# A change to a kernel

A Trainium2 kernel in raw Bass. Each change is traced through the code before it is run; then its result is given, and at the end why.

## The inputs

The reference program's inputs, by name, type and shape:

~~~text
x: float32 [4, 512, 256]
ctx_1024: float32 [4, 512, 256]
mask_Bx1x1xS2_if0: int32 [4, 1, 1, 512]
g_xattn: float32 [1]
g_ffn: float32 [1]
L0_xattn_wq: float32 [256, 256]
L0_xattn_bq: float32 [256]
L0_xattn_wk: float32 [256, 256]
L0_xattn_bk: float32 [256]
L0_xattn_wv: float32 [256, 256]
L0_xattn_bv: float32 [256]
L0_xattn_gqw: float32 [512, 1]
L0_xattn_gkw: float32 [512, 1]
L0_xattn_wo: float32 [256, 256]
L0_xattn_bo: float32 [256]
L0_ffn_Wq: float32 [256, 256]
L0_ffn_bq: float32 [256]
L0_ffn_Wk: float32 [256, 256]
L0_ffn_bk: float32 [256]
L0_ffn_Wv: float32 [256, 256]
L0_ffn_bv: float32 [256]
L0_ffn_Wo: float32 [256, 256]
L0_ffn_bo: float32 [256]
L0_ffn_router_w: float32 [256, 1]
L0_ffn_router_b: float32 [1]
L0_ffn_W1: float32 [4, 256, 1024]
L0_ffn_b1: float32 [4, 1024]
L0_ffn_W2: float32 [4, 1024, 256]
L0_ffn_b2: float32 [4, 256]
L0_ffn_ln1_g: float32 [256]
L0_ffn_ln1_b: float32 [256]
L0_ffn_ln2_g: float32 [256]
L0_ffn_ln2_b: float32 [256]
~~~

## The kernel

This version passes the check below. Parts that the changes do not touch are left out, as marked.

~~~python
import numpy as np
import concourse.bass as bass
from concourse import mybir
from contextlib import ExitStack
fp32 = mybir.dt.float32
fp32r = mybir.dt.float32r
int32 = mybir.dt.int32
uint32 = mybir.dt.uint32
ALU = mybir.AluOpType
ACT = mybir.ActivationFunctionType
AX = mybir.AxisListType
def gated_block_kernel(nc, x, ctx, g_xattn, g_ffn, wq, bq, wk, bk, wv, bv, gqw, gkw, wo, bo,
                       Wq, Bq, Wk, Bk, Wv, Bv, Wo, Bo, router_w, router_b, W1, b1, W2, b2,
                       ln1_g, ln1_b, ln2_g, ln2_b, out):
    B, S, D = x.shape
    H = 16
    DH = D // H
    E, _, F = W1.shape
    P = 128
    TT = S // P
    KD = D // P
    NT = B * TT
    NTOK = B * S
    NF = F // P
    EPS = 1e-5
# ... lines 26 to 28 left out
    SLOT = 256
    SA = SLOT // P
    MAXS = NTOK // SLOT + E - 1
    COLS = (MAXS + 1) * SA
    PAD = 2 * NTOK
    qk_dram = nc.dram_tensor("qk_dram", (4, 2, P, S), fp32, kind="Internal").ap()
    m_dram = nc.dram_tensor("m_dram", (2, 32, 4, 32), fp32, kind="Internal").ap()
    x1_dram = nc.dram_tensor("x1_dram", (NTOK, D), fp32, kind="Internal").ap()
    res_dram = nc.dram_tensor("res_dram", (NTOK, D), fp32, kind="Internal").ap()
    xf_dram = nc.dram_tensor("xf_dram", (NTOK, D), fp32, kind="Internal").ap()
    es = ExitStack()
    with es:
        def sb(name, shape, dt=fp32):
            return es.enter_context(nc.sbuf_tensor(name, shape, dt))
# ... lines 43 to 49 left out
        rows_bc = sb("rows_bc", [P, 9, D])
        BO, BO2, BV, G1, B1, RW, G2, B2, GRW = range(9)
        b1_col = sb("b1_col", [P, E * NF])
# ... lines 53 to 60 left out
        t_r = sb("t_r", [P, TT, D])
# ... lines 62 to 75 left out
        mv = [sb(f"mv{l}", [P, TT, 2]) for l in range(3)]
        var_eps = sb("var_eps", [P, TT])
        rstd = [sb(f"rstd{l}", [P, TT]) for l in range(3)]
# ... lines 79 to 81 left out
        keys = sb("keys", [P, NT])
        b2_bc = sb("b2_bc", [P, E, D])
        with ExitStack() as attention:
            def att(name, shape, dt=fp32):
                return attention.enter_context(nc.sbuf_tensor(name, shape, dt))
            W1_sb = att("W1_sb", [P, E * KD, F])
# ... lines 88 to 103 left out
        xin, cin = xc[:, 0:TT, :], xc[:, TT:2 * TT, :]
        xT, cT = xcT[:, 0:KD, :], xcT[:, KD:2 * KD, :]
        oT = oC[:, 0:KD, :]
        W2_sb = [xc, xcT[:, :, :].rearrange("p k (h d) -> p (k h) d", d=D), oC[:, :, :].rearrange("p k (h d) -> p (k h) d", d=D), w_first]
# ... lines 108 to 120 stand in the diff
        slot_x = sb("slot_x", [P, SA, D])
        slot_z = sb("slot_z", [P, SA, D])
# ... lines 123 to 140 stand in the diff
        pv = psum("pv", [P, 512])
        SEMS = {}
        def sems(names):
            return [SEMS.setdefault(n, sem(n)) for n in names.split()]
        x_loaded, c_loaded, w_loaded, W_loaded, gates_loaded = sems("x_loaded c_loaded w_loaded W_loaded gates_loaded")
        pool_ready, stack_ready, v1_ready, consts_ready, gates_ready = sems("pool_ready stack_ready v1_ready consts_ready gates_ready")
        bn_done, ve_done = sems("bn_done ve_done")
        mv_done, rstd_done = sems("mv_done0 mv_done1 mv_done2"), sems("rstd_done0 rstd_done1 rstd_done2")
        rg_done, xg_done, csum_done, g4_done, gk_done, t1_done, o_done, xb_done, x1_done, src_done, res_done = sems(
            "rg_done xg_done csum_done g4_done gk_done t1_done o_done xb_done x1_done src_done res_done")
        xT_full, cT_full, gv_full, Q_full, V_full, Y_full, sT_full, qk_full, v_full, O_full, A_full = sems(
            "xT_full cT_full gv_full Q_full V_full Y_full sT_full qk_full v_full O_full A_full")
        xT_done, cT_done, sT_done, hi_done, lo_done, v_done, max_done, mneg_done, mT_done = sems(
            "xT_done cT_done sT_done hi_done lo_done v_done max_done mneg_done mT_done")
        m_stored, x1_stored, res_stored, xf_stored, r_loaded = sems("m_stored x1_stored res_stored xf_stored r_loaded")
        m_loaded, qk_stored, stack_loaded = sems("m_loaded0 m_loaded1"), sems("qk_stored0 qk_stored1 qk_stored2 qk_stored3"), sems("stack0 stack1 stack2 stack3")
        sc_full, exp_done, pv_done, av_done, rec_done, an_done, aT_done = sems("sc_full exp_done pv_done av_done rec_done an_done aT_done")
# ... lines 158 to 174 stand in the diff
            return m // 16, m // 8 % 2, m // 2 % 4, 1 - m % 2
        def rows_of(c, n):
            return slice(64 * c, 64 * c + n)
# ... lines 178 to 187 left out
        VECTOR = {-103: (("x", 0),), -101: (("x", 1),), -100: (("x", 2),), -98: (("x", 3), ("x", TT)),
                  -93: (("scale", 0),), -92: (("scale", 1),), -91: (("scale", 2), ("scale", 3)), -88: (("cT", 0),), -86: (("cT", 1),), -81: (("gv", 0),),
                  -79: (("Q", 0),), -76: (("V", 0),), -73: (("Q", 1),), -71: (("V", 1),), -65: (("Y", 0),), -64: (("x1", 0),), -62: (("x1", 1),),
                  -63: (("Y", 1),), -61: (("x1", 2),), -60: (("x1", 3), ("x1", TT)), -56: (("src", 0), ("src", 1)), -54: (("src", 2), ("src", 3)),
                  -43: (("q", 0),), -40: (("q", 1),), -38: (("k", 0),), -35: (("k", 1),), -33: (("v", 0),), -31: (("v", 1),),
                  75: (("O", 0),), 76: (("r", 0),), 77: (("O", 1),), 78: (("r", 1),), 79: (("r", 2),), 80: (("r", 3), ("r", TT)),
                  81: (("dot", 0),), 83: (("dot", 1),), 86: (("dot", 2),), 96: (("dot", 3),), 111: (("xn", 0), ("xn", 1)), 113: (("xn", 2), ("xn", 3))}
        VECTOR.update({16 * g + 18 + i: ((part, g),) for g in range(G) for i, part in ((0, "av"), (1, "rec")) + (((4, "aT"),) if g % 2 else ())})
# ... lines 196 to 204 stand in the diff
        OVER = 7
        FIRST_PART = [("cT", 0), ("cT", 1), ("xT", 0), ("xT", 1), ("gv", 0), ("Q", 0), ("V", 0), ("Q", 1), ("V", 1), ("Y", 0), ("Y", 1)]
        LEAD = FIRST_PART + [("sT", 0), ("sT", 1), ("q", 0), ("q", 1), ("k", 0), ("k", 1), ("v", 0), ("v", 1)]
        def at(table, u):
            return [(b, table[u - b * UNITS]) for b in range(B) if u - b * UNITS in table and (b > 0 or u >= -8)]
        def side_bank(task, i):
            return 1 if task in ("gv", "V") else 0 if task == "Q" else i % 2
        def wait(eng, s, value):
            if isinstance(value, int) and value <= 0:
                return
            eng.wait_ge(s, value)
# ... lines 216 to 220 left out
        def sp_program(sp):
# ... lines 222 to 271 left out
            for t in range(2):
                for hh in range(HG):
                    for gg in range(2):
# ... lines 275 to 277 left out
                        sp.dma_start(w_sb["Wo"][r:r + DH, t, :], Wo[h * DH:(h + 1) * DH, :]).then_inc(W_loaded, 16)
            load_batch(1)
            for side_of, js in (("q", (0, 1)), ("k", (2, 3))):
                for j in js:
                    store_qk(0, j)
                sp.wait_ge(stack_ready, 1)
                load_stack(0, 0, side_of)
# ... lines 285 to 291 stand in the diff
                                 (Q_full, B * 2), (V_full, B * 2), (Y_full, B * 2)):
                        sp.wait_ge(s, v)
# ... lines 294 to 300 stand in the diff
                        load_batch(b)
                    elif what == "store":
                        store_qk(b, i)
                    elif what == "stack":
                        if b > 0:
                            load_stack(b, i)
                    elif what == "maxima":
                        move_maxima(b, i)
                if u in FIRST_LAYERS:
# ... lines 310 to 315 stand in the diff
            pool.wait_ge(pool_ready, 2)
            nc.gpsimd.affine_select(out=ident[:, :], in_=ident[:, :], compare_op=ALU.not_equal, fill=1.0,
                                    base=0, pattern=[[-1, P]], channel_multiplier=1).then_inc(pool_ready, 1)
            steps = [0]
            def rsqrt(b, l):
                steps[0] += 1
                pool.wait_ge(mv_done[l], b * TT + TT)
                nc.gpsimd.tensor_scalar(var_eps[:, :], mv[l][:, :, 1], EPS, None, ALU.add).then_inc(ve_done, 1)
                pool.wait_ge(ve_done, steps[0])
                nc.gpsimd.tensor_tensor(rstd[l][:, :], var_eps[:, :], mhalf[:, :], ALU.pow).then_inc(rstd_done[l], 1)
# ... lines 326 to 328 left out
            def scale(b):
                rsqrt(b, 0)
                nc.gpsimd.tensor_tensor(rg[:, :], rstd[0][:, :], gqw_col[:, :], ALU.mult).then_inc(rg_done, 1)
            def bias(b):
                pool.wait_ge(xg_done, b * TT + TT)
                if b == 0:
                    pool.wait_ge(consts_ready, CONSTS)
                for t in range(TT):
# ... lines 337 to 342 stand in the diff
                for t in range(TT):
                    nc.gpsimd.tensor_tensor(t_a[:, t, :], t_a[:, t, :], rows_bc[:, BO2, :], ALU.add).then_inc(res_done, 1)
                pool.wait_ge(res_done, b * TT + TT)
                pool.dma_start(token_rows(res_dram, b), t_a[:, :, :]).then_inc(res_stored, 16)
                if b == 0:
                    load_residual(0)
            def load_residual(b):
                pool.wait_ge(res_stored, b * 16 + 16)
                pool.dma_start(t_r[:, :, :], token_rows(res_dram, b)).then_inc(r_loaded, 16)
# ... lines 352 to 354 left out
            def ffn_input(b):
                for t in range(TT):
                    pool.wait_ge(xn_done, b * TT + t + 1)
                    nc.gpsimd.tensor_tensor(t_r[:, t, :], t_r[:, t, :], rows_bc[:, G1, :], ALU.mult).then_inc(xfm_done, 1)
                for t in range(TT):
                    pool.wait_ge(xfm_done, b * TT + t + 1)
                    nc.gpsimd.tensor_tensor(t_r[:, t, :], t_r[:, t, :], rows_bc[:, B1, :], ALU.add).then_inc(xf_done, 1)
                pool.wait_ge(xf_done, b * TT + TT)
                pool.dma_start(token_rows(xf_dram, b), t_r[:, :, :]).then_inc(xf_stored, 16)
                if b < B - 1:
                    pool.wait_ge(xf_stored, b * 16 + 16)
                    load_residual(b + 1)
            nc.gpsimd.memset(KS[:, :, :].bitcast(fp32), 1.0).then_inc(stack_ready, 1)
            pool.wait_ge(stack_ready, 1)
            pool.wait_ge(gates_loaded, 48)
            pool.wait_ge(pool_ready, 3)
# ... lines 371 to 387 stand in the diff
                nc.gpsimd.tensor_tensor(an[:, :, g % 2, :], av_v[:, :, 0:DH], rec[:, :].unsqueeze(2).broadcast_to([P, S // 32, DH]), ALU.mult).then_inc(an_done, 1)
            for u in range(BEGIN, END + OVER):
                for b, what in at(GPSIMD, u):
                    if what[0] == "an":
                        normalised(b, what[1])
                    if what == "ln0":
                        scale(b)
                    elif what == "bias":
# ... lines 396 to 411 stand in the diff
            nc.scalar.activation(tg[:, :], gates[:, :], ACT.Tanh).then_inc(gates_ready, 1)
            def side_work(task, i, b):
                bank = side[side_bank(task, i)]
                if task == "xT":
                    act.wait_ge(xT_full, b * 2 + i + 1)
                    nc.scalar.activation(xT[:, i, :], bank[:, :], ACT.Identity, accum_out=xsum[:, i:i + 1]).then_inc(xT_done, 1)
                elif task == "cT":
                    act.wait_ge(cT_full, b * 2 + i + 1)
                    nc.scalar.activation(cT[:, i, :], bank[:, :], ACT.Identity).then_inc(cT_done, 1)
                elif task == "sT":
                    act.wait_ge(sT_full, b * 2 + i + 1)
                    nc.scalar.activation(srcT[:, i, :], bank[:, :], ACT.Identity).then_inc(sT_done, 1)
                elif task in "qk":
                    j = i + 2 * (task == "k")
                    act.wait_ge(qk_full, b * 4 + j + 1)
                    wait(act, qk_stored[j], b * 16)
                    nc.scalar.activation(HL[:, j, 0, :], bank[:, :], ACT.Identity, bias=cols[:, 3 + j // 2, i:i + 1]).then_inc(hi_done, 1)
# ... lines 429 to 442 left out
        def dve_program(dve):
# ... lines 444 to 583 left out
            for task, i in LEAD:
# ... lines 585 to 589 left out
                if (task, i) == ("Y", 1):
                    for t in range(TT + 1):
                        side_work("x1", t, 0)
                    for t in range(TT):
                        side_work("src", t, 0)
            for u in range(BEGIN, END + OVER):
                if 0 <= u + AHEAD < END:
                    row_maximum(u + AHEAD)
# ... lines 598 to 608 stand in the diff
            before_side = [None, None]
            def transposes(bank, src, c, full):
                for t in range(TT):
                    last = nc.tensor.transpose(bank[:, t * P:(t + 1) * P], src[:, t, c * P:(c + 1) * P], ident[:, :])
                last.then_inc(full, 1)
            def features_out(bank, w, c, src, k, full):
                last = nc.tensor.matmul(bank[:, :], w[:, k, c * P:(c + 1) * P], src[:, k, :], start=(k == 0), stop=(k == KD - 1))
                if k == KD - 1:
                    last.then_inc(full, 1)
            def tokens_out(bank, w, j, src, tt, full):
                t = 2 * j + tt
                for k in range(KD):
                    last = nc.tensor.matmul(bank[:, tt * D:(tt + 1) * D], src[:, k, t * P:(t + 1) * P], w[:, k, :], start=(k == 0), stop=(k == KD - 1))
                if tt == 1:
                    last.then_inc(full, 1)
            def side_work(task, i, half, b):
                bank = side[side_bank(task, i)]
                if half == 0:
                    if before_side[side_bank(task, i)]:
                        wait(pe, *before_side[side_bank(task, i)])
                    before_side[side_bank(task, i)] = release(task, i, b)
                if task == "xT":
                    pe.wait_ge(xg_done, b * TT + TT)
                    transposes(bank, t_a, i, xT_full)
                elif task == "cT":
                    pe.wait_ge(c_loaded, b * 16 + 16)
                    transposes(bank, cin, i, cT_full)
                elif task == "gv":
                    pe.wait_ge(xT_done, b * 2 + 2)
                    pe.wait_ge(csum_done, b * 2 + 2)
                    for a, (w, s) in enumerate((("wq", xsum), ("wk", csum))):
                        for c in range(KD):
                            for k in range(KD):
                                last = nc.tensor.matmul(bank[:, a * KD + c:a * KD + c + 1], w_sb[w][:, k, c * P:(c + 1) * P], s[:, k:k + 1], start=(k == 0), stop=(k == KD - 1))
                    last.then_inc(gv_full, 1)
                elif task == "Q":
                    features_out(bank, w_sb["wq"], i, xT, half, Q_full)
                elif task == "V":
                    features_out(bank, w_sb["wv"], i, cT, half, V_full)
                elif task == "Y":
                    pe.wait_ge(o_done, b * 2 + 2)
                    tokens_out(bank, w_sb["wo"], i, oT, half, Y_full)
                elif task == "sT":
                    pe.wait_ge(src_done, b * TT + TT)
                    transposes(bank, t_a, i, sT_full)
                elif task in "qk":
                    pe.wait_ge(sT_done, b * 2 + 2)
                    features_out(bank, w_sb["W" + task], i, srcT, half, qk_full)
                elif task == "v":
                    tokens_out(bank, w_sb["Wv"], i, srcT, half, v_full)
                elif task == "O":
                    pe.wait_ge(aT_done, b * 2 + 2)
                    tokens_out(bank, w_sb["Wo"], i, aT, half, O_full)
# ... lines 662 to 675 left out
            def weighted_values(r):
# ... lines 677 to 682 left out
                for hh in range(HG):
                    pair, c = pair_of(g % G, hh)
                    last = nc.tensor.matmul(pv[32 * hh:32 * hh + 32, :], V1[b % 2][:, kc, 8 * c + pair, :],
# ... lines 686 to 697 left out
            for u in range(BEGIN, END + OVER):
# ... lines 699 to 707 left out
                for b, (task, i, half) in at(BLOCKS, u):
                    side_work(task, i, half, b)
            for i in range(2):
                for half in range(2):
                    side_work("O", i, half, B - 1)
            tail_pe(pe)
        hid_bank = [bank[:, 0:SLOT] for bank in (sc[0], sc[1], amax[2], side[1])]
        PARTS = ((0, 0), (1, 0), (0, 1))
# ... lines 716 to 751 stand in the diff
                pool.sem_inc(pool_passed, 1)
                for a in range(SA):
                    nc.gpsimd.indirect_dma_start(out_rows, bass.IndirectOffsetOnAxis(ap=ids_now[:, a:a + 1], axis=0), slot_z[:, a, :], None,
                                                 bounds_check=NTOK - 1, oob_is_err=False).then_inc(out_stored, 16)
            def sent(n):
                pool.wait_ge(out_stored, (n + 1) * 16 * SA)
# ... lines 758 to 768 stand in the diff
                    pool.wait_ge(xb_ready, i + 2)
                    pool.sem_inc(pool_passed, 1)
# ... lines 771 to 776 stand in the diff
                    send(i)
                    load_rows(slot_x1, x1_dram, load_now, slot_x1_loaded)
                    sent(i)
# ... lines 780 to 794 stand in the diff
            act.wait_ge(ends_ready, 1)
            act.sem_inc(hid_done, 4)
            def x_high(n):
                act.wait_ge(slot_T, n + 1)
                nc.scalar.activation(slot_xT[:, 0, :, :].rearrange("p k n -> p (k n)"), side[0][:, :], ACT.Identity).then_inc(slot_xh, 1)
            x_high(0)
            for e, first, end in expert_slots(act):
                with act.Fori(first, end) as i:
                    for f in range(NF):
# ... lines 804 to 810 stand in the diff
            dve.wait_ge(dot_done, B * (TT + 2))
            dve.wait_ge(bn_done, B * 3 * TT)
            step = [0]
            def link(ins):
                step[0] += 1
                ins.then_inc(route_step, 1)
                dve.wait_ge(route_step, step[0])
# ... lines 818 to 865 stand in the diff
                nc.vector.tensor_tensor(slot_xT[:, 1, :, :].rearrange("p k n -> p (k n)"), side[0][:, :], slot_xT[:, 0, :, :].bitcast(fp32).rearrange("p k n -> p (k n)"), ALU.subtract).then_inc(slot_xT_done, 1)
# ... lines 867 to 889 stand in the diff
                    nc.vector.tensor_scalar(slot_z[:, a, :], slot_z[:, a, :], mv[0][:, a, 0:1], rstd[0][:, a:a + 1], ALU.subtract, ALU.mult).then_inc(z_step, 1)
# ... lines 891 to 923 stand in the diff
            pe.wait_ge(ends_ready, 1)
            pe.sem_inc(y_full, 1)
            def transpose_x(n):
                pe.wait_ge(slot_x_loaded, (n + 1) * 16 * SA)
                for k in range(KD):
                    for a in range(SA):
                        last = nc.tensor.transpose(side[0][:, k * SLOT + a * P:k * SLOT + (a + 1) * P], slot_x[:, a, k * P:(k + 1) * P], ident[:, :])
                last.then_inc(slot_T, 1)
            def up(e, i, f):
# ... lines 933 to 940 stand in the diff
                if f == 0:
# ... lines 942 to 955 stand in the diff
                        up(e, i, f)
                        if f >= 4:
                            down(e, i, f - 4)
                    transpose_x(i + 1)
                    for f in range(NF - 4, NF):
                        down(e, i, f)
            pe.wait_ge(slot_free, end + 2)
            pe.wait_ge(slot_x_loaded, (end + 1) * 16 * SA)
# ... lines 964 to 998 left out
~~~

## The check

Each version is built for the chip and then run in the instruction-level simulator with its race detector on. The run must end, and the outputs must be finite and agree with the reference within bounds. A version can fail by a data race, a semaphore race, a deadlock, NaN or inf, wrong values, a read of memory that it has not written, or a refusal by the build. The simulator fills memory that was never written with NaN and refuses most reads of bytes that still belong to an earlier tile.

## Change 1, to the kernel above

~~~diff
--- before.py
+++ after.py
@@ -108,13 +108,16 @@
         hid = t_a[:, :, :].rearrange("p t d -> p (t d)").rearrange("p (r f n) -> p r f n", r=2, f=2)
         W1_lo = sb("W1_lo", [P, E * KD, F], fp32r)
         W2_lo = sb("W2_lo", [P, E * NF, D], fp32r)
-        W1_hi = sb("W1_hi", [P, E * KD, F], fp32r)
-        hid_lo, hid_hi = sb("hid_lo", [P, NF, SLOT], fp32r), sb("hid_hi", [P, NF, SLOT], fp32r)
+        W1_hi = [sb(f"W1_hi{e}", [P, KD, F], fp32r) for e in range(1, E)]
+        hid_hi, hid_lo = sb("hid_hi", [P, NF, SLOT], fp32r), sb("hid_lo", [P, NF, SLOT], fp32r)
         lo_hot = hid_hi[:, :, :].rearrange("p f n -> p (f n)").rearrange("p (t n) -> p t n", n=P)
+        W1_hi.insert(0, sb("W1_hi0", [P, KD, F], fp32r))
         slot_xT = sb("slot_xT", [P, 2, KD, SLOT], fp32r)
-        W2_hi = sb("W2_hi", [P, E * NF, D], fp32r)
+        W2_hi = [sb(f"W2_hi{e}", [P, NF, D], fp32r) for e in range(E)]
         before = sb("before", [P, P])
         ones = sb("ones", [P, P])
+        expert_id = sb("expert_id", [P, E])
+        not_first = sb("not_first", [P, E, NT])
         thresholds = sb("thresholds", [P, NTOK // SLOT])
         lo_is, hi_is = sb("lo_is", [P, P]), sb("hi_is", [P, COLS])
         token_id = sb("token_id", [P, NT])
@@ -123,18 +126,17 @@
         slot_xb = sb("slot_xb", [P, SA, D])
         slot_x1 = sb("slot_x1", [P, SA, D])
         hi_hot = sb("hi_hot", [P, 2, NT, COLS], fp32r)
-        lo_f, hi_f = sb("lo_f", [P, NT]), sb("hi_f", [P, NT])
-        ids_f, load_f = sb("ids_f", [P, COLS]), sb("load_f", [P, COLS])
+        hi_f = sb("hi_f", [P, NT])
         ids, load_ids = sb("ids", [P, COLS], int32), sb("load_ids", [P, COLS], int32)
         ids_now, load_now, load_next_ids = sb("ids_now", [P, SA], int32), sb("load_now", [P, SA], int32), sb("load_next_ids", [P, SA], int32)
         r_int, r_int2 = sb("r_int", [P, NT], int32), sb("r_int2", [P, NT], int32)
-        r_f = sb("r_f", [P, 4, NT])
+        r_f = sb("r_f", [P, NT])
         onehot, upto, place = sb("onehot", [P, E, NT]), sb("upto", [P, E, NT]), sb("place", [P, E, NT])
-        counts = sb("counts", [P, 2, E, NT])
         n_over = sb("n_over", [P, E, NTOK // SLOT])
         n_slots, ends, base = sb("n_slots", [P, E]), sb("ends", [P, E]), sb("base", [P, E])
         ends_i = sb("ends_i", [P, E], int32)
-        pos_f, pos_i = sb("pos_f", [P, NT]), sb("pos_i", [P, NT], int32)
+        pos_f = sb("pos_f", [P, NT])
+        pos_i, lo_i = sb("pos_i", [P, NT], int32), sb("lo_i", [P, NT], int32)
         out_rows = out.rearrange("b s d -> (b s) d")
         amax = [psum(f"amax{i}", [P, 512]) for i in range(3)]
         sc, side = [[psum(f"{n}{i}", [P, 512]) for i in range(2)] for n in ("sc", "side")]
@@ -158,17 +160,18 @@
         r_done, dot_done, xn_done, xfm_done, xf_done, keys_ready = sems("r_done dot_done xn_done xfm_done xf_done keys_ready")
         w2_loaded, route_step, onehot_done, counts_full, ends_ready, tok_id = sems(
             "w2_loaded route_step onehot_done counts_full ends_ready tok_id")
-        slot_x_loaded, slot_x1_loaded, slot_ids, slot_free, xb_ready, x1_ready, slot_out, out_stored, slot_T, slot_xh, slot_xT_done = sems(
-            "slot_x_loaded slot_x1_loaded slot_ids slot_free xb_ready x1_ready slot_out out_stored slot_T slot_xh slot_xT_done")
+        slot_x_loaded, slot_x1_loaded, slot_ids, slot_free, xb_ready, slot_out, out_stored, slot_T, slot_xh, slot_xT_done = sems(
+            "slot_x_loaded slot_x1_loaded slot_ids slot_free xb_ready slot_out out_stored slot_T slot_xh slot_xT_done")
         hot_done, ids_full, ids_ready = sems("hot_done ids_full ids_ready")
-        hid_full, hid_done, hid_high, hid_split, slot_mv, slot_ve, slot_rstd, z_step, y_full, y_free, w_high, w_split_dve, w_split_pool, x0_ready = sems(
-            "hid_full hid_done hid_high hid_split slot_mv slot_ve slot_rstd z_step y_full y_free w_high w_split_dve w_split_pool x0_ready")
+        hid_full, hid_done, hid_split, slot_mv, slot_ve, slot_rstd, z_step, y_full, y_free, w_high, w_split_dve, x0_ready, w_early, xg1_done, x1b_done, early_split, xf_last, ids0_ready = sems(
+            "hid_full hid_done hid_split slot_mv slot_ve slot_rstd z_step y_full y_free w_high w_split_dve x0_ready w_early xg1_done x1b_done early_split xf_last ids0_ready")
         av_v = av[:, :].rearrange("p (n d) -> p n d", d=32)
-        pool_passed, = sems("pool_passed")
+        pool_passed, dve_passed = sems("pool_passed dve_passed")
         W_LOADS, W_LOADS2 = 2 + 5 + 8 + 1 + 4, 3 + 16
         CONSTS = 12
-        POOL_CONSTS = 4
-        W2_LOADS = E * KD + 2 * E + 2
+        POOL_CONSTS = 6
+        EARLY_LOADS, W2_LOADS = KD + 2 * 2, (E - 1) * KD + 2 * (E - 2) + 2
+        TOK_CONSTS = 6
         def pair_of(g, hh):
             return 2 * g + hh // 2, hh % 2
         def maximum_of(m):
@@ -196,9 +199,11 @@
         QUEUE = {-117: ("load", 0), -42: ("store", 0), -39: ("store", 1), -37: ("store", 2), -34: ("store", 3),
                  -31: ("stack", 0), -22: ("stack", 1), -10: ("stack", 2), 2: ("stack", 3)}
         QUEUE.update({16 * g - 8: ("maxima", g) for g in range(G)})
-        GPSIMD = {-98: "ln0", -90: "bias", -59: "ln1", -47: "residual", 80: "ln2", 113: "xf"}
+        GPSIMD = {-98: "ln0", -90: "bias", -59: "ln1", -53: "x1", -47: "residual", 80: "ln2", 113: "xf"}
         GPSIMD.update({16 * g + 20: ("an", g) for g in range(G)})
         FIRST_LAYERS = {14 + 14 * i: i for i in range(E * KD)}
+        EARLY = [(w, part) for w in (0, 1, 3) for part in range(2)]
+        SPLITS = {202 + 4 * i: i for i in range(2 * 3)}
         SECOND_LAYERS = {144 + 10 * i: i for i in range(2 * E)}
         BEGIN = -54
         END = B * UNITS
@@ -285,7 +290,7 @@
             for g in range(1, G):
                 load_stack(0, g)
             def load_first(e, k):
-                sp.dma_start(W1_sb[:, e * KD + k, :], W1[e, k * P:(k + 1) * P, :]).then_inc(w2_loaded, 16)
+                sp.dma_start(W1_sb[:, e * KD + k, :], W1[e, k * P:(k + 1) * P, :]).then_inc(w_early if e < 1 else w2_loaded, 16)
             def load_second(e, half):
                 if e == 0 and half == 0:
                     for s, v in ((x1_stored, B * 16), (src_done, B * TT), (cT_full, B * 2), (t1_done, B * 2), (csum_done, B * 2),
@@ -294,7 +299,7 @@
                     sp.dma_start(b1_col[:, :], b1.rearrange("e (f p) -> p (e f)", p=P), allow_slow_non_contiguous=True).then_inc(w2_loaded, 16)
                     sp.dma_start(b2_bc[:, :, :], b2.partition_broadcast(P)).then_inc(w2_loaded, 16)
                 n = NF // 2
-                sp.dma_start(W2_sb[e][:, half * n:(half + 1) * n, :], W2[e, half * n * P:(half + 1) * n * P, :].rearrange("(k p) d -> p k d", p=P)).then_inc(w2_loaded, 16)
+                sp.dma_start(W2_sb[e][:, half * n:(half + 1) * n, :], W2[e, half * n * P:(half + 1) * n * P, :].rearrange("(k p) d -> p k d", p=P)).then_inc(w_early if e < 2 else w2_loaded, 16)
             for u in range(BEGIN, END):
                 for b, (what, i) in at(QUEUE, u):
                     if what == "load" and b > 1:
@@ -310,6 +315,8 @@
                     load_first(FIRST_LAYERS[u] // KD, FIRST_LAYERS[u] % KD)
                 if u in SECOND_LAYERS:
                     load_second(SECOND_LAYERS[u] // 2, SECOND_LAYERS[u] % 2)
+            sp.wait_ge(xf_done, B * TT)
+            sp.dma_start(xf_dram[(B - 1) * S:B * S, :].rearrange("(t p) d -> p t d", p=P), t_r[:, :, :]).then_inc(xf_last, 16)
         def pool_program(pool):
             nc.gpsimd.memset(ident[:, :], 0.0).then_inc(pool_ready, 1)
             nc.gpsimd.memset(mhalf[:, :], -0.5).then_inc(pool_ready, 1)
@@ -337,6 +344,11 @@
                     nc.gpsimd.tensor_tensor(xin[:, t, :], xin[:, t, :], rows_bc[:, BO, :], ALU.add).then_inc(xb_done, 1)
             def src_scale(b):
                 rsqrt(b, 1)
+            def store_x1(b):
+                for t in range(TT):
+                    pool.wait_ge(src_done, b * TT + t + 1)
+                    nc.gpsimd.tensor_tensor(xin[:, t, :], xin[:, t, :], rows_bc[:, B2, :], ALU.add).then_inc(x1b_done, 1)
+                pool.wait_ge(x1b_done, b * TT + TT)
                 pool.dma_start(token_rows(x1_dram, b), xin[:, :, :]).then_inc(x1_stored, 16)
             def residual(b):
                 pool.wait_ge(sT_full, b * 2 + 2)
@@ -371,17 +383,31 @@
             scale(0)
             bias(0)
             src_scale(0)
+            store_x1(0)
             residual(0)
+            def split_early(w, part):
+                n = (KD, NF)[w % 2] // 2
+                whole, high, low = [t[:, part * n:(part + 1) * n, :] for t in expert_weights(w)]
+                if (w, part) == EARLY[0][:2]:
+                    pool.wait_ge(w_early, EARLY_LOADS * 16)
+                    pool.wait_ge(pv_done, (B - 1) * 16)
+                    for j in range(4):
+                        pool.wait_ge(qk_stored[j], B * 16)
+                nc.gpsimd.tensor_copy(high, whole).then_inc(early_split, 1)
+                pool.wait_ge(early_split, 2 * EARLY.index((w, part)) + 1)
+                nc.gpsimd.tensor_tensor(low, whole, high.bitcast(fp32), ALU.subtract).then_inc(early_split, 1)
             def routing_constants():
-                pool.wait_ge(pv_done, B * 16)
+                pool.wait_ge(sc_full, END)
                 for t, pattern, base_id, per_row in ((thresholds, [[SLOT, NTOK // SLOT]], 0, 0), (lo_is, [[1, P]], 0, 0),
-                                                     (hi_is, [[P, COLS]], 0, 0), (token_id, [[P, NT]], -PAD, 1)):
+                                                     (hi_is, [[P, COLS]], 0, 0), (token_id, [[P, NT]], -PAD, 1), (expert_id, [[1, E]], 0, 0)):
                     nc.gpsimd.iota(t[:, :], pattern, base=base_id, channel_multiplier=per_row, allow_small_or_imprecise_dtypes=True).then_inc(tok_id, 1)
                 nc.gpsimd.memset(ones[:, :], 1.0).then_inc(pool_ready, 1)
+                nc.gpsimd.memset(before[:, :], 0.0).then_inc(pool_ready, 1)
+                nc.gpsimd.memset(not_first[:, :, :], 1.0).then_inc(pool_ready, 1)
                 pool.wait_ge(pool_ready, POOL_CONSTS)
-                nc.gpsimd.affine_select(out=before[:, :], in_=ones[:, :], compare_op=ALU.is_gt, fill=0.0,
+                nc.gpsimd.memset(not_first[:, :, 0], 0.0).then_inc(pool_ready, 1)
+                nc.gpsimd.affine_select(out=before[:, :], in_=before[:, :], compare_op=ALU.is_gt, fill=-1.0,
                                         base=0, pattern=[[1, P]], channel_multiplier=-1).then_inc(tok_id, 1)
-                pool.wait_ge(tok_id, 5)
             def normalised(b, g):
                 pool.wait_ge(rec_done, b * G + g + 1)
                 wait(pool, aT_done, b * 2 + g // 2)
@@ -396,16 +422,18 @@
                         bias(b)
                     elif what == "ln1":
                         src_scale(b)
+                    elif what == "x1":
+                        store_x1(b)
                     elif what == "residual":
                         residual(b)
                     elif what == "ln2":
                         ffn_scale(b)
                     elif what == "xf":
                         ffn_input(b)
+                if u in SPLITS:
+                    split_early(*EARLY[SPLITS[u]])
             routing_constants()
-            split_weights(pool, nc.gpsimd, w_split_pool, (2,))
             ffn_scale(B - 1)
-            ffn_input(B - 1)
             tail_pool(pool)
         def act_program(act):
             act.wait_ge(gates_loaded, 48)
@@ -598,11 +626,13 @@
                 for b, tasks in at(VECTOR, u):
                     for task, i in tasks:
                         side_work(task, i, b)
-            split_weights(dve, nc.vector, w_split_dve, (0, 1))
+            split_weights(dve, nc.vector, w_split_dve, (2,))
             side_work("O", 0, B - 1)
+            side_work("r", 0, B - 1)
+            side_work("r", 1, B - 1)
             side_work("O", 1, B - 1)
-            for task, n in (("r", TT + 1), ("dot", TT), ("xn", TT)):
-                for t in range(n):
+            for task, tiles in (("r", range(2, TT + 1)), ("dot", range(TT))):
+                for t in tiles:
                     side_work(task, t, B - 1)
             tail_dve(dve)
         def pe_program(pe):
@@ -716,36 +746,36 @@
         def expert_weights(w):
             e = w // 2
             if w % 2 == 0:
-                return [t[:, e * KD:(e + 1) * KD, :] for t in (W1_sb, W1_hi, W1_lo)]
-            return [W2_sb[e][:, :, :]] + [t[:, e * NF:(e + 1) * NF, :] for t in (W2_hi, W2_lo)]
+                return [W1_sb[:, e * KD:(e + 1) * KD, :], W1_hi[e][:, :, :], W1_lo[:, e * KD:(e + 1) * KD, :]]
+            return [W2_sb[e][:, :, :], W2_hi[e][:, :, :], W2_lo[:, e * NF:(e + 1) * NF, :]]
         def expert_slots(eng):
             first = 0
             for e in range(E):
                 end = eng.value_load(ends_i[0:1, e:e + 1], min_val=e + 1, max_val=MAXS - (E - 1 - e))
                 yield e, first, end
                 first = end
+        LATE = (2, 4, 5, 6, 7)
         def split_weights(eng, ops, done, which):
             for w in which:
                 whole, high, low = expert_weights(w)
-                eng.wait_ge(w_high, w + 1)
+                eng.wait_ge(w_high, LATE.index(w) + 1)
                 ops.tensor_tensor(low, whole, high.bitcast(fp32), ALU.subtract).then_inc(done, 1)
         def tail_pool(pool):
             def load_rows(to, dram, at, s):
                 for a in range(SA):
                     nc.gpsimd.indirect_dma_start(to[:, a, :], None, dram, bass.IndirectOffsetOnAxis(ap=at[:, a:a + 1], axis=0)).then_inc(s, 16)
-            split_weights(pool, nc.gpsimd, w_split_pool, (3, 4))
+            nc.gpsimd.iota(ids_now[:, :], [[0, SA]], base=PAD, channel_multiplier=0).then_inc(ids0_ready, 1)
             pool.wait_ge(x1_stored, B * 16)
-            pool.wait_ge(xf_stored, B * 16)
+            pool.wait_ge(xf_stored, (B - 1) * 16)
+            pool.wait_ge(xf_last, 16)
             pool.wait_ge(ids_ready, 2)
             load_rows(slot_x, xf_dram, load_ids, slot_x_loaded)
-            nc.gpsimd.iota(ids_now[:, :], [[0, SA]], base=PAD, channel_multiplier=0).then_inc(xb_ready, 1)
-            nc.gpsimd.memset(slot_x1[:, :, :], 0.0).then_inc(x1_ready, 1)
+            load_rows(slot_x1, x1_dram, load_ids, slot_x1_loaded)
             pool.sem_inc(slot_free, 1)
+            pool.wait_ge(ids0_ready, 1)
             def finish(n):
-                pool.wait_ge(slot_mv, n * SA + SA)
+                pool.wait_ge(slot_ve, n + 1)
                 pool.sem_inc(pool_passed, 1)
-                nc.gpsimd.tensor_scalar(var_eps[:, 0:SA], mv[0][:, 0:SA, 1], EPS, None, ALU.add).then_inc(slot_ve, 1)
-                pool.wait_ge(slot_ve, n + 1)
                 nc.gpsimd.tensor_tensor(rstd[0][:, 0:SA], var_eps[:, 0:SA], mhalf[:, 0:SA], ALU.pow).then_inc(slot_rstd, 1)
             def send(n):
                 pool.wait_ge(slot_out, n * SA + SA)
@@ -758,11 +788,6 @@
                 pool.sem_inc(slot_free, 1)
             for e, first, end in expert_slots(pool):
                 with pool.Fori(first, end) as i:
-                    finish(i)
-                    pool.wait_ge(y_free, i + 1)
-                    pool.sem_inc(pool_passed, 1)
-                    pool.wait_ge(slot_x_loaded, (i + 1) * 16 * SA)
-                    nc.gpsimd.tensor_tensor(slot_xb[:, :, :], slot_x[:, :, :], b2_bc[:, e:e + 1, :].broadcast_to([P, SA, D]), ALU.add).then_inc(xb_ready, 1)
                     nc.gpsimd.tensor_copy(load_next_ids[:, :], load_ids[:, bass.ds(i * SA + SA, SA)]).then_inc(slot_ids, 1)
                     pool.wait_ge(slot_ids, i * 3 + 1)
                     pool.sem_inc(pool_passed, 1)
@@ -771,6 +796,9 @@
                     pool.wait_ge(slot_T, i + 1)
                     pool.sem_inc(pool_passed, 1)
                     load_rows(slot_x, xf_dram, load_next_ids, slot_x_loaded)
+                    finish(i)
+                    pool.wait_ge(slot_x1_loaded, i * (16 * SA) + 16 * SA)
+                    pool.sem_inc(pool_passed, 1)
                     nc.gpsimd.tensor_copy(load_now[:, :], load_ids[:, bass.ds(i * SA, SA)]).then_inc(slot_ids, 1)
                     pool.wait_ge(slot_ids, i * 3 + 2)
                     pool.sem_inc(pool_passed, 1)
@@ -780,15 +808,13 @@
                     nc.gpsimd.tensor_copy(ids_now[:, :], ids[:, bass.ds(i * SA, SA)]).then_inc(slot_ids, 1)
                     pool.wait_ge(slot_ids, i * 3 + 3)
                     pool.sem_inc(pool_passed, 1)
-                    pool.wait_ge(slot_x1_loaded, (i + 1) * 16 * SA)
-                    nc.gpsimd.tensor_tensor(slot_x1[:, :, :], slot_x1[:, :, :], rows_bc[:, B2:B2 + 1, :].broadcast_to([P, SA, D]), ALU.add).then_inc(x1_ready, 1)
             finish(end)
             send(end)
             sent(end)
         def tail_act(act):
             act.wait_ge(w2_loaded, W2_LOADS * 16)
             act.wait_ge(pv_done, B * 16)
-            for w in range(2 * E):
+            for w in LATE:
                 whole, high, low = expert_weights(w)
                 nc.scalar.activation(high, whole, ACT.Identity).then_inc(w_high, 1)
             act.wait_ge(res_stored, B * 16)
@@ -804,7 +830,9 @@
                         q = f // 2
                         act.wait_ge(hid_full, i * NF + f + 1)
                         act.wait_ge(hid_split, i * (NF // 2) + q + 1)
-                        nc.scalar.activation(hid[:, q % 2, f % 2, :], hid_bank[f % 4], ACT.Relu, bias=b1_col[:, e * NF + f:e * NF + f + 1]).then_inc(hid_done, 1)
+                        bias = b1_col[:, e * NF + f:e * NF + f + 1]
+                        nc.scalar.activation(hid[:, q % 2, f % 2, :], hid_bank[f % 4], ACT.Relu, bias=bias)
+                        nc.scalar.activation(hid_hi[:, f, :], hid_bank[f % 4], ACT.Relu, bias=bias).then_inc(hid_done, 1)
                     x_high(i + 1)
         def tail_dve(dve):
             dve.wait_ge(keys_ready, B)
@@ -818,48 +846,50 @@
             link(nc.vector.scalar_tensor_tensor(keys[:, :], means[:, :], gsum[:, 2:3], dots[:, :], ALU.mult, ALU.subtract))
             link(nc.vector.scalar_tensor_tensor(keys[:, :], keys[:, :], -1.0, rstds[:, :], ALU.mult, ALU.mult))
             link(nc.vector.tensor_scalar(keys[:, :], keys[:, :], gsum[:, 3:4], None, ALU.add))
-            dve.wait_ge(tok_id, 5)
+            dve.wait_ge(tok_id, TOK_CONSTS)
+            dve.wait_ge(pool_ready, POOL_CONSTS + 1)
             link(nc.vector.tensor_copy(r_int[:, :], keys[:, :]))
-            link(nc.vector.tensor_copy(r_f[:, 0, :], r_int[:, :]))
-            link(nc.vector.tensor_tensor(r_f[:, 1, :], r_f[:, 0, :], keys[:, :], ALU.is_gt))
-            link(nc.vector.tensor_tensor(r_f[:, 2, :], r_f[:, 0, :], r_f[:, 1, :], ALU.subtract))
-            link(nc.vector.tensor_copy(r_int[:, :], r_f[:, 2, :]))
-            link(nc.vector.tensor_scalar(r_int2[:, :], r_int[:, :], E - 1, None, ALU.bitwise_and))
-            link(nc.vector.tensor_copy(r_f[:, 3, :], r_int2[:, :]))
-            for e in range(E):
-                nc.vector.tensor_scalar(onehot[:, e, :], r_f[:, 3, :], float(e), None, ALU.is_equal).then_inc(onehot_done, 1)
+            link(nc.vector.tensor_tensor(r_f[:, :], r_int[:, :], keys[:, :], ALU.is_gt))
+            link(nc.vector.tensor_tensor(r_int2[:, :], r_int[:, :], r_f[:, :], ALU.subtract))
+            link(nc.vector.tensor_scalar(r_int[:, :], r_int2[:, :], E - 1, None, ALU.bitwise_and))
+            nc.vector.tensor_tensor(onehot[:, :, :], r_int[:, :].unsqueeze(1).broadcast_to([P, E, NT]), expert_id[:, :].unsqueeze(2).broadcast_to([P, E, NT]), ALU.is_equal).then_inc(onehot_done, 1)
+            for t in range(TT):
+                nc.vector.scalar_tensor_tensor(t_r[:, t, :], t_r[:, t, :], mv[2][:, t, 0:1], rows_bc[:, G1, :], ALU.subtract, ALU.mult).then_inc(xg1_done, 1)
             dve.wait_ge(counts_full, 1)
-            link(nc.vector.tensor_copy(counts[:, :, :, :].rearrange("p a e t -> p (a e t)"), pv[:, 0:2 * E * NT]))
-            for e in range(E):
-                link(nc.vector.tensor_tensor_scan(upto[:, e, :], ones[:, 0:NT], counts[:, 1, e, :], 0.0, ALU.mult, ALU.add))
-            for e in range(E):
-                link(nc.vector.tensor_scalar(n_over[:, e, :], thresholds[:, :], upto[:, e, NT - 1:NT], None, ALU.is_lt))
+            count = pv[:, E * NT:2 * E * NT].rearrange("p (e t) -> p e t", e=E)
+            link(nc.vector.tensor_tensor_scan(upto[:, :, :].rearrange("p e t -> p (e t)"), not_first[:, :, :].rearrange("p e t -> p (e t)"), pv[:, E * NT:2 * E * NT], 0.0, ALU.mult, ALU.add))
+            link(nc.vector.tensor_tensor(n_over[:, :, :], thresholds[:, :].unsqueeze(1).broadcast_to([P, E, NTOK // SLOT]), upto[:, :, NT - 1:NT].broadcast_to([P, E, NTOK // SLOT]), ALU.is_lt))
             link(nc.vector.reduce_sum(n_slots[:, :], n_over[:, :, :], AX.X))
             link(nc.vector.tensor_scalar(n_slots[:, :], n_slots[:, :], 1.0, None, ALU.max))
             link(nc.vector.tensor_tensor_scan(ends[:, :], ones[:, 0:E], n_slots[:, :], 0.0, ALU.mult, ALU.add))
             nc.vector.tensor_copy(ends_i[:, :], ends[:, :]).then_inc(ends_ready, 1)
+            nc.vector.tensor_tensor(place[:, :, :], upto[:, :, :], pv[:, 0:E * NT].rearrange("p (e t) -> p e t", e=E), ALU.add).then_inc(route_step, 1)
+            step[0] += 1
             link(nc.vector.tensor_tensor(base[:, :], ends[:, :], n_slots[:, :], ALU.subtract))
-            link(nc.vector.tensor_scalar(base[:, :], base[:, :], float(SLOT), None, ALU.mult))
-            link(nc.vector.tensor_tensor(place[:, :, :], upto[:, :, :], counts[:, 1, :, :], ALU.subtract))
-            link(nc.vector.tensor_tensor(place[:, :, :], place[:, :, :], counts[:, 0, :, :], ALU.add))
-            link(nc.vector.tensor_tensor(place[:, :, :], place[:, :, :], base[:, :].unsqueeze(2).broadcast_to([P, E, NT]), ALU.add))
+            link(nc.vector.scalar_tensor_tensor(place[:, :, :], base[:, :].unsqueeze(2).broadcast_to([P, E, NT]), float(SLOT), place[:, :, :], ALU.mult, ALU.add))
             link(nc.vector.tensor_tensor(place[:, :, :], place[:, :, :], onehot[:, :, :], ALU.mult))
             link(nc.vector.reduce_sum(pos_f[:, :], place[:, :, :].rearrange("p e t -> p t e"), AX.X))
             link(nc.vector.tensor_copy(pos_i[:, :], pos_f[:, :]))
-            link(nc.vector.tensor_scalar(r_int[:, :], pos_i[:, :], P - 1, None, ALU.bitwise_and))
-            link(nc.vector.tensor_copy(lo_f[:, :], r_int[:, :]))
-            link(nc.vector.tensor_tensor(hi_f[:, :], pos_f[:, :], lo_f[:, :], ALU.subtract))
-            link(nc.vector.tensor_tensor(hi_hot[:, 0, :, :], hi_is[:, :].unsqueeze(1).broadcast_to([P, NT, COLS]), hi_f[:, :].unsqueeze(2).broadcast_to([P, NT, COLS]), ALU.is_equal))
+            link(nc.vector.tensor_scalar(lo_i[:, :], pos_i[:, :], P - 1, None, ALU.bitwise_and))
+            link(nc.vector.tensor_tensor(hi_f[:, :], pos_f[:, :], lo_i[:, :], ALU.subtract))
+            nc.vector.tensor_tensor(hi_hot[:, 0, :, :], hi_is[:, :].unsqueeze(1).broadcast_to([P, NT, COLS]), hi_f[:, :].unsqueeze(2).broadcast_to([P, NT, COLS]), ALU.is_equal).then_inc(hot_done, 1)
+            def low_hot(t):
+                nc.vector.tensor_tensor(lo_hot[:, t:t + 4, :], lo_is[:, :].unsqueeze(1).broadcast_to([P, 4, P]), lo_i[:, t:t + 4].unsqueeze(2).broadcast_to([P, 4, P]), ALU.is_equal).then_inc(hot_done, 1)
+            low_hot(0)
+            dve.wait_ge(hot_done, 1)
             nc.vector.tensor_tensor(hi_hot[:, 1, :, :], hi_hot[:, 0, :, :].bitcast(fp32), token_id[:, :].unsqueeze(2).broadcast_to([P, NT, COLS]), ALU.mult).then_inc(hot_done, 1)
-            nc.vector.tensor_tensor(lo_hot[:, :, :], lo_is[:, :].unsqueeze(1).broadcast_to([P, NT, P]), lo_f[:, :].unsqueeze(2).broadcast_to([P, NT, P]), ALU.is_equal).then_inc(hot_done, 1)
-            split_weights(dve, nc.vector, w_split_dve, (5, 6, 7))
+            dve.wait_ge(rstd_done[2], B)
+            dve.wait_ge(xg1_done, TT)
+            for t in range(TT):
+                nc.vector.scalar_tensor_tensor(t_r[:, t, :], t_r[:, t, :], rstd[2][:, t:t + 1], rows_bc[:, B1, :], ALU.mult, ALU.add).then_inc(xf_done, 1)
+                if t > 0:
+                    low_hot(4 * t)
             dve.wait_ge(ids_full, 1)
-            link(nc.vector.tensor_scalar(ids_f[:, :], pv[:, 0:COLS], float(PAD), None, ALU.add))
-            link(nc.vector.tensor_scalar(load_f[:, :], ids_f[:, :], float(NTOK - 1), None, ALU.min))
-            nc.vector.tensor_copy(load_ids[:, :], load_f[:, :]).then_inc(ids_ready, 1)
-            nc.vector.tensor_copy(ids[:, :], ids_f[:, :]).then_inc(ids_ready, 1)
+            nc.vector.tensor_scalar(load_ids[:, :], pv[:, 0:COLS], float(PAD), float(NTOK - 1), ALU.add, ALU.min).then_inc(ids_ready, 1)
+            nc.vector.tensor_scalar(ids[:, :], pv[:, 0:COLS], float(PAD), None, ALU.add).then_inc(ids_ready, 1)
+            nc.vector.memset(slot_xb[:, :, :], 0.0).then_inc(x0_ready, 1)
+            split_weights(dve, nc.vector, w_split_dve, (4, 5, 6, 7))
             dve.wait_ge(w2_loaded, W2_LOADS * 16)
-            dve.wait_ge(ends_ready, 1)
             dve.sem_inc(hid_split, 2)
             def x_low(n):
                 dve.wait_ge(slot_xh, n + 1)
@@ -867,23 +897,28 @@
             def split_hidden(i, q):
                 dve.wait_ge(hid_done, i * NF + 2 * q + 2 + 4)
                 high, low = [h[:, 2 * q:2 * q + 2, :] for h in (hid_hi, hid_lo)]
-                nc.vector.tensor_copy(high, hid[:, q % 2, :, :]).then_inc(hid_high, 1)
-                dve.wait_ge(hid_high, i * (NF // 2) + q + 1)
                 nc.vector.tensor_tensor(low, hid[:, q % 2, :, :], high.bitcast(fp32), ALU.subtract).then_inc(hid_split, 1)
-            def residual_stats(n):
+            def residual(n):
                 dve.wait_ge(xb_ready, n + 1)
                 dve.wait_ge(slot_free, n + 1)
                 dve.wait_ge(y_full, n + 1)
                 nc.vector.tensor_tensor(slot_z[:, 0, :], amax[0][:, 0:D], slot_xb[:, 0, :], ALU.add).then_inc(z_step, 1)
                 nc.vector.tensor_tensor(slot_z[:, 1, :], amax[1][:, 0:D], slot_xb[:, 1, :], ALU.add).then_inc(y_free, 1)
-                dve.wait_ge(z_step, n * 8 + 1)
                 dve.wait_ge(y_free, n + 1)
+                dve.sem_inc(z_step, 1)
+            def add_bias(e, n):
+                dve.wait_ge(slot_x_loaded, (n + 1) * 16 * SA)
+                nc.vector.tensor_tensor(slot_xb[:, :, :], slot_x[:, :, :], b2_bc[:, e:e + 1, :].broadcast_to([P, SA, D]), ALU.add).then_inc(xb_ready, 1)
+            def slot_stats(n):
                 for a in range(SA):
+                    dve.wait_ge(z_step, n * 8 + 2)
                     nc.vector.bn_stats(stats[:, a, :], slot_z[:, a, :]).then_inc(z_step, 1)
-                dve.wait_ge(z_step, n * 8 + 3)
-                dve.sem_inc(z_step, 1)
+                dve.wait_ge(z_step, n * 8 + 4)
+                dve.sem_inc(dve_passed, 1)
                 for a in range(SA):
                     nc.vector.bn_aggr(mv[0][:, a, :], stats[:, a, :]).then_inc(slot_mv, 1)
+                dve.wait_ge(slot_mv, n * SA + SA)
+                nc.vector.tensor_scalar(var_eps[:, 0:SA], mv[0][:, 0:SA, 1], EPS, None, ALU.add).then_inc(slot_ve, 1)
             def layernorm(n):
                 dve.wait_ge(slot_rstd, n + 1)
                 for a in range(SA):
@@ -891,33 +926,36 @@
                 for a in range(SA):
                     dve.wait_ge(z_step, n * 8 + 5 + a)
                     nc.vector.tensor_tensor(slot_z[:, a, :], slot_z[:, a, :], rows_bc[:, G2, :], ALU.mult).then_inc(z_step, 1)
-                dve.wait_ge(x1_ready, n + 1)
+                dve.wait_ge(slot_x1_loaded, (n + 1) * 16 * SA)
                 for a in range(SA):
                     dve.wait_ge(z_step, n * 8 + 7 + a)
                     nc.vector.tensor_tensor(slot_z[:, a, :], slot_z[:, a, :], slot_x1[:, a, :], ALU.add).then_inc(slot_out, 1)
-            nc.vector.memset(slot_xb[:, :, :], 0.0).then_inc(x0_ready, 1)
+            x_low(0)
             dve.wait_ge(x0_ready, 1)
-            x_low(0)
+            dve.sem_inc(xb_ready, 1)
             for e, first, end in expert_slots(dve):
                 with dve.Fori(first, end) as i:
-                    residual_stats(i)
+                    residual(i)
+                    add_bias(e, i)
                     split_hidden(i, 0)
+                    slot_stats(i)
                     split_hidden(i, 1)
                     layernorm(i)
                     split_hidden(i, 2)
                     split_hidden(i, 3)
                     x_low(i + 1)
-            residual_stats(end)
+            residual(end)
+            slot_stats(end)
             layernorm(end)
         def tail_pe(pe):
-            pe.wait_ge(tok_id, 5)
-            pe.wait_ge(onehot_done, E)
+            pe.wait_ge(tok_id, TOK_CONSTS)
+            pe.wait_ge(onehot_done, 1)
             oh = onehot[:, :, :].rearrange("p e t -> p (e t)")
             nc.tensor.matmul(pv[:, 0:E * NT], before[:, :], oh, start=True, stop=True)
             nc.tensor.matmul(pv[:, E * NT:2 * E * NT], ones[:, :], oh, start=True, stop=True).then_inc(counts_full, 1)
-            pe.wait_ge(hot_done, 2)
-            pe.wait_ge(route_step, 8)
             for t in range(NT):
+                if t % 4 == 0:
+                    pe.wait_ge(hot_done, (3, 4, 5, 6)[t // 4])
                 last = nc.tensor.matmul(pv[:, 0:COLS], lo_hot[:, t, :], hi_hot[:, 1, t, :], start=(t == 0), stop=(t == NT - 1))
             last.then_inc(ids_full, 1)
             pe.wait_ge(w2_loaded, W2_LOADS * 16)
@@ -933,8 +971,8 @@
                 pe.wait_ge(hid_done, i * NF + f + 1)
                 steps = [(k, part) for k in range(KD) for part in PARTS]
                 for k, (xp, wp) in steps:
-                    w = (W1_hi, W1_lo)[wp]
-                    last = nc.tensor.matmul(hid_bank[f % 4], w[:, e * KD + k, f * P:(f + 1) * P], slot_xT[:, xp, k, :], start=((k, (xp, wp)) == steps[0]), stop=((k, (xp, wp)) == steps[-1]))
+                    w = (W1_hi[e][:, k, f * P:(f + 1) * P], W1_lo[:, e * KD + k, f * P:(f + 1) * P])[wp]
+                    last = nc.tensor.matmul(hid_bank[f % 4], w, slot_xT[:, xp, k, :], start=((k, (xp, wp)) == steps[0]), stop=((k, (xp, wp)) == steps[-1]))
                 last.then_inc(hid_full, 1)
             def down(e, i, f):
                 pe.wait_ge(hid_split, i * (NF // 2) + f // 2 + 3)
@@ -942,14 +980,14 @@
                     pe.wait_ge(y_free, i + 1)
                 for a in range(SA):
                     for xp, wp in PARTS:
-                        w = (W2_hi, W2_lo)[wp][:, e * NF + f, :]
+                        w = (W2_hi[e][:, f, :], W2_lo[:, e * NF + f, :])[wp]
                         last = nc.tensor.matmul(amax[a][:, 0:D], (hid_hi, hid_lo)[xp][:, f, a * P:(a + 1) * P], w, start=(f == 0 and (xp, wp) == PARTS[0]), stop=(f == NF - 1 and (xp, wp) == PARTS[-1]))
                 if f == NF - 1:
                     last.then_inc(y_full, 1)
             transpose_x(0)
             for e, first, end in expert_slots(pe):
-                for done, w in ((w_split_dve, (2, 2, 3, 5)[e]), (w_split_pool, (0, 2, 3, 3)[e])):
-                    wait(pe, done, w)
+                wait(pe, early_split, 2 * len(EARLY))
+                wait(pe, w_split_dve, (0, 1, 3, 5)[e])
                 with pe.Fori(first, end) as i:
                     pe.wait_ge(slot_xT_done, i + 1)
                     for f in range(NF):
~~~

### Trace

1. The diff, hunk by hunk.
   - SBUF: `W1_hi` and `W2_hi` become lists, `hid_hi`/`hid_lo` swap places, `expert_id`, `not_first` and `lo_i` arrive, and `counts`, `lo_f`, `ids_f` and `load_f` go.
   - Semaphores: `w_early`, `early_split`, `xf_last`, `ids0_ready`, `xg1_done`, `x1b_done` and `dve_passed` are new. `x1_ready`, `hid_high` and `w_split_pool` go.
   - SP: weight loads are split over `w_early`/`w2_loaded`, and the last `xf_dram` store moves here.
   - Pool: `store_x1` adds B2, `split_early` runs in the loop, and the routing constants change.
   - ACT: `hid_hi` is written directly.
   - DVE: routing is shortened and computes the last batch's xf. `add_bias` and the `var_eps` add in `slot_stats` move here.
   - Pool slot loop: reordered, with several waits removed.
   - PE: new wait counts and weight views.

2. Load counts. With E=4, KD=2 and NF=8 (the four-bank list and the tuple `(3, 4, 5, 6)[t // 4]` fit NT=16, TT=4), `w_early` gets 2 first-layer and 4 second-layer loads. That equals `EARLY_LOADS = KD + 2 * 2` = 6. `w2_loaded` gets 6 + 4 + 2 = 12, which equals `W2_LOADS`. Closed.

3. Split weights. EARLY covers w = 0, 1, 3 in two parts each, with two increments per part, so 12 = `2 * len(EARLY)`. LATE is (2, 4, 5, 6, 7). PE waits (0, 1, 3, 5)[e]: e=1 needs w=2 (1), e=2 needs 4 and 5 (3), e=3 needs 6 and 7 (5). The early writes overlay released attention memory. Lines 88 to 103, which fix that layout, are left out, so the overlay cannot be decided here.

4. Routing values. `before` is now 0 where n > p and -1 elsewhere, so the first product is minus the count of tokens at or after n in its tile. `place = upto + pv` with inclusive `upto` gives earlier tiles plus earlier rows, as before. `not_first[:, :, 0]` = 0 restarts the flattened scan at each expert. `pool_ready` reaches 3 + 3 = 6, then 7 with that column, and DVE waits `POOL_CONSTS + 1` = 7. Each DVE instruction takes one PSUM tensor. Closed.

5. `hot_done`: hi_hot part 0 gives 1, `low_hot(0)` 2, hi_hot part 1 gives 3, then 4, 5, 6 for tiles 4, 8, 12. PE waits 3, 4, 5, 6. The `pv` reads by `place` come earlier on DVE's queue, which the Trainium skill's VectorE page says drains between operations. Closed.

6. Last xf. Pool makes 12 increments of `xf_done` for three batches, then DVE 4 more. DVE first waits `rstd_done[2]` >= B, raised by Pool after it awaited the earlier 12. SP waits 16, stores, and Pool waits `xf_last` 16 before the gather. Closed.

7. `hid_hi` from ACT. Could `(i, f)` overwrite data still read? PE issued every `down(i-1, ·)` before `up(i, f)`, and matmuls complete in order, so `hid_full` covers PE. The DVE split of the same q for i-1 is covered by `hid_split >= i*4 + q + 1` with its head start of 2: at q=0 this means splits through (i-1, 2). The plain `hid` activation has no increment, but ACT is strict FIFO and the second activation carries `hid_done`. Closed.

8. `z_step`: 1 for slot_z 0, a sem_inc to 2, stats to 4, subtract to 6, multiply to 8. The waits are 2, 4, 5+a, 7+a. Trip n=1 starts at 8. Closed. `var_eps` is rewritten by DVE only after `slot_rstd` of the previous trip, awaited in `layernorm`.

9. `slot_x1`: the initial gather gives 32, and trip i adds 32. `layernorm(n)` waits 32(n+1). At i=0 Pool waits 32, copies `load_now`, and later gathers; at i=1 it waits 64 before copying `load_now` again. This explicit completion wait covers the earlier gather's write of the tile and its read of the offset buffer.

10. `slot_x`: Pool regathers after `xb_ready >= i + 2` and `slot_T >= i + 1`. DVE gives one initial `xb_ready`, and `add_bias(e, i)` brings it to i+2 after waiting for the gather. The tile itself is covered. Progress at i=0: `residual(0)` needs `y_full` 1 (initial), `add_bias(0)` frees the gather of slot 1, PE transposes it, then `finish(0)` follows `slot_stats(0)`. No cycle appears.

11. Offset buffer of that gather: `nc.gpsimd.tensor_copy(load_next_ids[:, :], load_ids[...])` now opens the body. The removed block held `pool.wait_ge(slot_x_loaded, (i + 1) * 16 * SA)` before it. Is the gather of trip i-1, which reads `load_next_ids`, known complete at trip i?
   - At i=1, the gather issued in trip 0 raises `slot_x_loaded` to 64.
   - After issuing it, Pool waits `slot_ve` 1, `slot_x1_loaded` 32, `slot_ids` 2, `slot_out` 2, `slot_ids` 3 and `out_stored` 32.
   - `slot_ve` and `slot_out` come from `slot_stats(0)` and `layernorm(0)`. Between them DVE needs `hid_done` for f=3 of trip 0, which ACT raises from PE's `up` of f=3, issued before `transpose_x(1)`.
   - Apart from `out_stored`, none of these needs `slot_x_loaded` 64. The `xb_ready` 3 and `slot_T` 2 waits, which do, stand after the copy.
   - `out_stored` belongs to a later DMA.

12. Could reading the offsets at descriptor generation close it? The GPSIMD page says consecutive Pool instructions are no barrier between Q7 cores, and that cores 0 and 1 generate descriptors for all partitions while the copy is written by every core. Likely only a completion wait orders offset reads from the copy, and none remains. Whether the detector holds the offset read to DMA completion is not printed.

13. Remaining: `store_x1` changes `xin` only after `src_done`, and SP's load awaits `x1_stored` 16·B. The B2 row's load wait is in left-out lines. `routing_constants` now waits `sc_full`, whose overlay is also left out.

14. Forecast: values and progress hold. The loss of the `slot_x_loaded` wait before the copy into `load_next_ids` leaves a write against an outstanding gather's offset read from the second trip on, so a data race is the likeliest failure. A pass remains possible if offsets count as consumed at issue.

Verdict before the run: it fails with a data race (chance of passing: 46 in 100).

### Result

The version passed the check. It also gave the right result on a Trainium2 chip.

## Why change 1 passed

A near version failed with a semaphore race:

~~~text
SemaphoreRace: Pool (I-825) waits for semaphore $207 x0_ready >= 1, which can be met by Pool (I-805) (incremented it to 1) and also by DVE (I-3505) (incremented it to 2): on hardware the wait may pass after either.
~~~

From that version to this one:

~~~diff
--- before.py
+++ after.py
@@ -164,6 +164,6 @@
             "slot_x_loaded slot_x1_loaded slot_ids slot_free xb_ready slot_out out_stored slot_T slot_xh slot_xT_done")
         hot_done, ids_full, ids_ready = sems("hot_done ids_full ids_ready")
-        hid_full, hid_done, hid_split, slot_mv, slot_ve, slot_rstd, z_step, y_full, y_free, w_high, w_split_dve, x0_ready, w_early, xg1_done, x1b_done, early_split, xf_last = sems(
-            "hid_full hid_done hid_split slot_mv slot_ve slot_rstd z_step y_full y_free w_high w_split_dve x0_ready w_early xg1_done x1b_done early_split xf_last")
+        hid_full, hid_done, hid_split, slot_mv, slot_ve, slot_rstd, z_step, y_full, y_free, w_high, w_split_dve, x0_ready, w_early, xg1_done, x1b_done, early_split, xf_last, ids0_ready = sems(
+            "hid_full hid_done hid_split slot_mv slot_ve slot_rstd z_step y_full y_free w_high w_split_dve x0_ready w_early xg1_done x1b_done early_split xf_last ids0_ready")
         av_v = av[:, :].rearrange("p (n d) -> p n d", d=32)
         pool_passed, dve_passed = sems("pool_passed dve_passed")
@@ -765,5 +765,5 @@
                 for a in range(SA):
                     nc.gpsimd.indirect_dma_start(to[:, a, :], None, dram, bass.IndirectOffsetOnAxis(ap=at[:, a:a + 1], axis=0)).then_inc(s, 16)
-            nc.gpsimd.iota(ids_now[:, :], [[0, SA]], base=PAD, channel_multiplier=0).then_inc(x0_ready, 1)
+            nc.gpsimd.iota(ids_now[:, :], [[0, SA]], base=PAD, channel_multiplier=0).then_inc(ids0_ready, 1)
             pool.wait_ge(x1_stored, B * 16)
             pool.wait_ge(xf_stored, (B - 1) * 16)
@@ -773,5 +773,5 @@
             load_rows(slot_x1, x1_dram, load_ids, slot_x1_loaded)
             pool.sem_inc(slot_free, 1)
-            pool.wait_ge(x0_ready, 1)
+            pool.wait_ge(ids0_ready, 1)
             def finish(n):
                 pool.wait_ge(slot_ve, n + 1)
@@ -798,4 +798,6 @@
                     load_rows(slot_x, xf_dram, load_next_ids, slot_x_loaded)
                     finish(i)
+                    pool.wait_ge(slot_x1_loaded, i * (16 * SA) + 16 * SA)
+                    pool.sem_inc(pool_passed, 1)
                     nc.gpsimd.tensor_copy(load_now[:, :], load_ids[:, bass.ds(i * SA, SA)]).then_inc(slot_ids, 1)
                     pool.wait_ge(slot_ids, i * 3 + 2)
@@ -930,5 +932,5 @@
                     nc.vector.tensor_tensor(slot_z[:, a, :], slot_z[:, a, :], slot_x1[:, a, :], ALU.add).then_inc(slot_out, 1)
             x_low(0)
-            dve.wait_ge(x0_ready, 2)
+            dve.wait_ge(x0_ready, 1)
             dve.sem_inc(xb_ready, 1)
             for e, first, end in expert_slots(dve):
~~~

The risk with run evidence behind it, which the trace did not forecast, is the start-up signal for `ids_now`. Change 1 moves the iota's increment off `xb_ready`, and DVE still zeroes `slot_xb` with a memset that raises `x0_ready`.

In the near version both raised `x0_ready`. Pool waited for 1 and DVE for 2. The message names Pool's wait `x0_ready >= 1`, which Pool (I-805) or DVE (I-3505) can meet. I-805 is likely the iota and I-3505 the memset. DVE's memset does not wait for Pool's iota, so a count of 1 does not say which has finished. DVE's wait for 2 needed both and was not named.

In this version the iota has `.then_inc(ids0_ready, 1)`, and Pool has `pool.wait_ge(ids0_ready, 1)`. The memset alone raises `x0_ready`, and DVE waits for 1. Each wait therefore has one possible source. The diff also adds a `slot_x1_loaded` wait before the copy into `load_now`; the message does not concern it, and the near run does not show whether it was needed. `xb_ready` is also raised by DVE alone: `dve.sem_inc(xb_ready, 1)`, then `add_bias`.

The deciding rule comes from the message: a wait must not be open to an increment that it does not count, unless that increment is ordered after the wait or after the increments that the wait counts. The simulator pass shows that the checker accepts this version. The chip result is a separate run, and it was right.

The trace in hindsight. Step 12 went wrong, and step 14 and the verdict built the forecast of a data race on it. Step 11 is right that `slot_x_loaded` 64 is not awaited before trip 1's copy. Step 12 then says "only a completion wait orders offset reads from the copy, and none remains". It did not weigh the `out_stored` wait that step 11 lists, which is for Pool DMAs issued after the gather.

`pool.wait_ge(slot_ids, i * 3 + 2)` waits for a later Pool copy. By the GPSIMD page, that copy completes only when all eight cores have signalled, and a core starts it after its share of the previous instruction. Cores generating the gather's descriptors are therefore past it. That the offsets are read during this generation is an inference.

No step visited `ids0_ready` against `x0_ready`, the place the near run tests.

Step 5 closes with the drain, which the VectorE page says is not a data fence. The actual guard is PE's wait for `hot_done` 3, raised by DVE instructions after `place`.

To carry over. When a start-up increment moves to another semaphore, list every engine that raises that semaphore and check, for each wait, that every increment it does not count is ordered after the wait or after the increments it counts. Before calling a gather's offset buffer unguarded, check for an awaited full count of a Pool DMA issued after the gather.
